# A change to a kernel

A Trainium2 kernel in raw Bass. Each change is traced through the code before it is run; then its result is given, and at the end why.

## The inputs

From the reference program:

~~~python
kernel_name = 'mk_flamingo_gated_d4_seqx_r8_5a6b1c'
~~~

The reference program's inputs, by name, type and shape:

~~~text
x: float32 [8, 56, 256]
ctx_2048: float32 [8, 1500, 256]
mask_BxS2_ik0: int32 [8, 1500]
mask_BxS2_bf1: bool [8, 1500]
g_xattn: float32 [4]
g_ffn: float32 [4]
L0_xattn_Wq: float32 [256, 256]
L0_xattn_bq: float32 [256]
L0_xattn_Wk: float32 [256, 256]
L0_xattn_bk: float32 [256]
L0_xattn_Wv: float32 [256, 256]
L0_xattn_bv: float32 [256]
L0_xattn_Wo: float32 [256, 256]
L0_xattn_bo: float32 [256]
L0_xattn_ln_gamma: float32 [256]
L0_xattn_ln_beta: float32 [256]
L0_xattn_residual_scale: float32 []
L0_ffn_w_gate_router: float32 [8, 256]
L0_ffn_w_gate_proj: float32 [8, 96, 256]
L0_ffn_w_up_proj: float32 [8, 96, 256]
L0_ffn_w_down_proj: float32 [8, 256, 96]
L1_xattn_Wq: float32 [256, 256]
L1_xattn_Wk: float32 [256, 64]
L1_xattn_Wv: float32 [256, 64]
L1_xattn_Wo: float32 [256, 256]
L1_ffn_gate_w: float32 [32, 256]
L1_ffn_Wg: float32 [32, 96, 256]
L1_ffn_Wu: float32 [32, 96, 256]
L1_ffn_Wd: float32 [32, 256, 96]
L2_xattn_Wq: float32 [256, 256]
L2_xattn_Wg: float32 [256, 256]
L2_xattn_bg: float32 [256]
L2_xattn_Wkv: float32 [512, 256]
L2_xattn_Wo: float32 [256, 256]
L2_ffn_W_router: float32 [256, 8]
L2_ffn_We_gate: float32 [8, 256, 176]
L2_ffn_We_up: float32 [8, 256, 176]
L2_ffn_We_down: float32 [8, 176, 256]
L2_ffn_Ws_gate: float32 [256, 352]
L2_ffn_Ws_up: float32 [256, 352]
L2_ffn_Ws_down: float32 [352, 256]
L3_xattn_Wq: float32 [256, 256]
L3_xattn_bq: float32 [256]
L3_xattn_Wkv: float32 [256, 512]
L3_xattn_bkv: float32 [512]
L3_xattn_Wp: float32 [256, 256]
L3_xattn_bp: float32 [256]
L3_ffn_wa: float32 [256, 16]
L3_ffn_rg: float32 [16, 256, 128]
L3_ffn_rgb: float32 [16, 128]
L3_ffn_rw1: float32 [16, 256, 128]
L3_ffn_rb1: float32 [16, 128]
L3_ffn_rw2: float32 [16, 128, 256]
L3_ffn_rb2: float32 [16, 256]
L3_ffn_sg: float32 [2, 256, 128]
L3_ffn_sgb: float32 [2, 128]
L3_ffn_sw1: float32 [2, 256, 128]
L3_ffn_sb1: float32 [2, 128]
L3_ffn_sw2: float32 [2, 128, 256]
L3_ffn_sb2: float32 [2, 256]
~~~

## The kernel

This version passes the check below. Parts that the changes do not touch are left out, as marked.

~~~python
import math
import numpy as np
import concourse.bass as bass
from concourse import mybir
from contextlib import ExitStack
FP32 = mybir.dt.float32
BF16 = mybir.dt.bfloat16
U32 = mybir.dt.uint32
I32 = mybir.dt.int32
U8 = mybir.dt.uint8
ALU = mybir.AluOpType
ACT = mybir.ActivationFunctionType
X_AXIS = mybir.AxisListType.X
XY_AXES = mybir.AxisListType.XY
B, S, D = 8, 56, 256
N_TOK = B * S
TT, NT = 112, 4
T = 1500
KP, KN = 125, 12
KC = 500
H, HD = 16, 16
# ... lines 22 to 26 left out
class Stage:
    def __init__(self, nc, name):
        self.nc, self.name, self.stack, self.semaphores = nc, name, ExitStack(), []
    def sb(self, name, shape, dt=FP32):
        return self.stack.enter_context(self.nc.sbuf_tensor(f"{self.name}_{name}", shape, dt))
    def ps(self, name, shape, dt=FP32):
        return self.stack.enter_context(self.nc.psum_tensor(f"{self.name}_{name}_ps", shape, dt))
    def sem(self, name):
        self.semaphores.append(self.stack.enter_context(self.nc.semaphore(f"{self.name}_{name}")))
        return self.semaphores[-1]
    def sems(self, name, n):
        return [self.sem(f"{name}{k}") for k in range(n)]
    def start_at_one(self, *semaphores):
        flat = list(semaphores)
        while any(isinstance(x, list) for x in flat):
            flat = [y for x in flat for y in (x if isinstance(x, list) else [x])]
        for k, x in enumerate(flat):
            (self.nc.sync, self.nc.gpsimd, self.nc.scalar, self.nc.vector)[k % 4].sem_inc(x, 1)
# ... lines 45 to 59 left out
def in_order(engine, sem, start=0):
    count = [start]
    def link(instruction):
        count[0] += 1
        instruction.then_inc(sem, 1)
        engine.wait_ge(sem, count[0])
        return count[0]
# ... lines 67 to 70 left out
        loaded, gates_raw_ready = st.sem("loaded"), st.sem("gates_raw_ready")
# ... lines 72 to 92 left out
def norm_stage(P, k):
    nc = P.nc
    with Stage(nc, f"norm{k}") as st:
# ... lines 96 to 101 left out
        dve_step, var_ready, std_ready = st.sem("dve_step"), st.sem("var_ready"), st.sem("std_ready")
# ... lines 103 to 132 left out
def ffn_stage(P, k, E, n, F, routing, weight_e, biased=False):
    nc, dram = P.nc, P.dram
    with Stage(nc, f"ffn{k}") as st:
# ... lines 136 to 166 left out
        router_done, dve_step, logits_ready = st.sem("router_done"), st.sem("dve_step"), st.sem("logits_ready")
# ... lines 168 to 221 left out
        def _(act):
# ... lines 223 to 230 left out
            with act.Fori(0, n // 2) as i:
                for s in range(2):
                    act.wait_ge(gate_done[s], i + 1)
                    act.wait_ge(h_ready[s], i + 1)
                    if biased:
                        nc.scalar.activation(act_g[:, s, :], gate_ps[s][0:F, 0:N_TOK], ACT.Gelu,
                                             bias=b_gate[:, s]).then_inc(act_ready[s], 1)
# ... lines 238 to 330 left out
def xattn0_stage(P):
    nc, dram = P.nc, P.dram
    HH = 8
    with Stage(nc, "xa0") as st:
# ... lines 335 to 339 left out
        zeros = st.sb("zeros", [KP, HH * S])
        escale, ebias = ([st.sb(f"{n}{s}", [KP, KN]) for s in range(2)] for n in ("escale", "ebias"))
        qT = st.sb("qT", [128, 2, N_TOK])
        oT = st.sb("oT", [128, 2, N_TOK])
# ... lines 344 to 351 left out
        num, den, rden, unit = (st.sb(n, [128, S]) for n in ("num", "den", "rden", "unit"))
# ... lines 353 to 359 left out
        loaded, ctx_loaded = st.sem("loaded"), st.sems("ctx_loaded", 2)
# ... lines 361 to 364 left out
        exp_done, pv_done, acc_done = st.sems("exp_done", 3), st.sems("pv_done", 3), st.sems("acc_done", 3)
        den_done, taken = st.sem("den_done"), st.sems("taken", 2)
        dve_step, scale_ready = st.sem("dve_step"), st.sems("scale_ready", 2)
# ... lines 368 to 372 left out
        PER = 9
# ... lines 374 to 388 left out
        def _(pe):
# ... lines 390 to 396 left out
            with pe.Fori(0, B // 2) as i:
                for s in range(2):
# ... lines 399 to 414 left out
                    def weigh(m):
                        h, n = m // KN, m % KN
                        pe.wait_ge(exp_done[m % 3], RU * b + m // 3 + 2)
                        if n == 0:
                            pe.wait_ge(taken[h], b + 1)
                            pe.wait_ge(proj_free[0], PER * b + PER + 1)
                            pe.wait_ge(proj_free[1], PER * b + PER + 1)
                        nc.tensor.matmul(pv_ps[h][:, 0:HH * S], v[s][:, n, h * 128:(h + 1) * 128], probs[m % 3][:],
                                         start=(n == 0), stop=(n == KN - 1)).then_inc(pv_done[m % 3], 1)
# ... lines 424 to 478 left out
        def _(act):
# ... lines 480 to 483 left out
            with act.Fori(0, B // 2) as i:
                for s in range(2):
                    b = 2 * i + s
                    act.wait_ge(att_done[s], i + 1)
                    for u in range(6):
                        h, c3 = u // 3, u % 3
                        act.wait_ge(proj_done[u % 2], PER * b + u // 2 + 1)
                        nc.scalar.activation(kT[s][:, h, c3 * KC:(c3 + 1) * KC], proj_ps[u % 2][:, 0:KC], ACT.Identity,
                                             bias=bk[:, h:h + 1]).then_inc(proj_free[u % 2], 1)
                    for m in range(M):
# ... lines 494 to 499 left out
                        nc.scalar.activation(probs[m % 3][:], clipped[m % 3][:], ACT.Exp, bias=ebias[s][:, at:at + 1],
                                             scale=escale[s][:, at:at + 1]).then_inc(exp_done[m % 3], 1)
# ... lines 502 to 504 left out
        def _(dve):
# ... lines 506 to 509 left out
            with dve.Fori(0, B // 2) as i:
                for s in range(2):
# ... lines 512 to 520 left out
                    def take(h):
                        E0 = 9 * (2 * b + h)
                        steps = [0]
                        def done(ins):
                            steps[0] += 1
                            ins.then_inc(dve_step, 1)
                            dve.wait_ge(dve_step, 2 + E0 + steps[0])
# ... lines 528 to 568 left out
def xattn1_stage(P):
    nc, dram = P.nc, P.dram
    G, HG, GD = 4, 4, 64
    R, NR = 128, 7
    KA = GD + 3
    with Stage(nc, "xa1") as st:
# ... lines 575 to 578 left out
        oT = st.sb("oT", [GD, HG, N_TOK])
# ... lines 580 to 582 left out
        qA = [st.sb(f"qA{s}", [KA, G, HG, S]) for s in range(2)]
# ... lines 584 to 586 left out
        negmax, den, rden = st.sb("negmax", [R, NR]), st.sb("den", [R, NR]), st.sb("rden", [R, NR])
# ... lines 588 to 592 left out
        loaded, ctx_loaded, keep_loaded = st.sem("loaded"), st.sems("ctx_loaded", 2), st.sems("keep_loaded", 2)
        q_done, q_ready = st.sem("q_done"), st.sem("q_ready")
        proj_done, proj_free = st.sem("proj_done"), st.sem("proj_free")
        qA_ready, mask_ready, pv_done = st.sems("qA_ready", 2), st.sems("mask_ready", 2), st.sems("pv_done", 2)
        score_done, max_done, exp_done, norm_done = (st.sem("score_done"), st.sem("max_done"), st.sem("exp_done"),
                                                     st.sem("norm_done"))
        turn_done, turn_free = st.sems("turn_done", 2), st.sems("turn_free", 2)
        rows_done, dve_step, taken, o_done = st.sem("rows_done"), st.sem("dve_step"), st.sem("taken"), st.sem("o_done")
# ... lines 601 to 603 left out
        PER = 5
# ... lines 605 to 622 left out
        def _(pe):
# ... lines 624 to 632 left out
            with pe.Fori(0, B // 2) as i:
                for s in range(2):
# ... lines 635 to 642 left out
                    for half in range(2):
                        pe.wait_ge(proj_free, PER * b + 3 + half + 1)
                        for n in range(6):
                            t0 = (half * 6 + n) * KP
# ... lines 647 to 659 left out
                    def turn_and_weigh(r):
                        pe.wait_ge(norm_done, NR * b + r + 1)
                        for q in range(QT):
# ... lines 663 to 666 left out
                            for n in range(4):
                                t0 = (q * 4 + n) * KP
# ... lines 669 to 703 left out
        def _(act):
# ... lines 705 to 707 left out
            with act.Fori(0, B // 2) as i:
                for s in range(2):
# ... lines 710 to 723 left out
                    for r in range(NR):
                        act.wait_ge(max_done, NR * b + r + 1)
                        nc.scalar.activation(probs[r % 2][:], score_ps[:, :, 0:KC], ACT.Exp, bias=negmax[:, r:r + 1],
                                             accum_out=den[:, r:r + 1]).then_inc(exp_done, 1)
# ... lines 728 to 731 left out
        def _(dve):
# ... lines 733 to 740 left out
            with dve.Fori(0, B // 2) as i:
                for s in range(2):
# ... lines 743 to 765 left out
                    dve.wait_ge(dve_step, (NR + 1) * b + NR + 1)
# ... lines 767 to 772 left out
def xattn2_stage(P):
    nc, dram = P.nc, P.dram
    with Stage(nc, "xa2") as st:
# ... lines 776 to 780 left out
        gateT, oT = st.sb("gateT", [128, 2, N_TOK]), st.sb("oT", [128, 2, N_TOK])
        ctxT = [st.sb(f"ctxT{s}", [128, KT, T]) for s in range(2)]
        RING = 3
# ... lines 784 to 786 left out
        rden = st.sb("rden", [128, 2, S])
        kv_ps = [st.ps(f"kv{r}", [128, 512]) for r in range(RING)]
        sum_ps = [st.ps(f"sum{h}", [128, 512]) for h in range(2)]
        out_ps = st.ps("out", [128, 512])
        q_ps = [st.ps(f"q{h}", [128, 512]) for h in range(2)]
        loaded, ctx_loaded = st.sem("loaded"), st.sems("ctx_loaded", 2)
        q_done, q_low, q_exp, gate_done, gate_ready = (st.sem("q_done"), st.sem("q_low"), st.sem("q_exp"),
                                                       st.sem("gate_done"), st.sem("gate_ready"))
        kv_done, low_done, relu_done, exp_done = (st.sems(n, RING) for n in ("kv_done", "low_done", "relu_done", "exp_done"))
        fk_done, used = st.sems("fk_done", RING), st.sems("used", RING)
        v_done = st.sems("v_done", RING)
        sum_done, sum_read, out_done, out_read = st.sems("sum_done", 2), st.sem("sum_read"), st.sem("out_done"), st.sem("out_read")
        dve_step, o_done, dve_q = st.sem("dve_step"), st.sem("o_done"), st.sem("dve_q")
# ... lines 800 to 815 left out
        def _(pe):
            load_wait(pe, loaded, N_LOADS)
            for w, done in ((wq, q_done), (wg, gate_done)):
                for h in range(2):
# ... lines 820 to 824 left out
                    last.then_inc(done, 1)
# ... lines 826 to 860 left out
            pe.wait_ge(out_read, B + 1)
# ... lines 862 to 867 left out
        def _(act):
            load_wait(act, loaded, N_LOADS)
            for h in range(2):
                act.wait_ge(q_low, 2 * h + 1)
                nc.scalar.activation(eq[:, h, :], lq[:, h, :], ACT.Exp).then_inc(q_exp, 1)
            for h in range(2):
                act.wait_ge(gate_done, h + 1)
                nc.scalar.activation(gateT[:, h, :], q_ps[h][:, 0:N_TOK], ACT.Sigmoid, bias=bg[:, h:h + 1]).then_inc(gate_ready, 1)
            with act.Fori(0, B // 2) as i:
                for s in range(2):
                    b = 2 * i + s
                    for n in range(KN):
# ... lines 880 to 884 left out
                        nc.scalar.activation(ek[r][:], low[r][:], ACT.Exp).then_inc(exp_done[r], 1)
        @block.vector
        def _(dve):
# ... lines 888 to 893 left out
            for h in range(2):
                dve.wait_ge(q_exp, h + 1)
                dve.wait_ge(q_low, 4)
                nc.vector.tensor_tensor(fq[:, h, :], fq[:, h, :], eq[:, h, :], ALU.add).then_inc(dve_q, 1)
            dve.wait_ge(loaded, 16 * N_LOADS)
            with dve.Fori(0, B // 2) as i:
                for s in range(2):
                    b = 2 * i + s
                    for n in range(KN):
                        r = n % RING
                        dve.wait_ge(kv_done[r], RU * b + n // RING + 1)
                        dve.wait_ge(exp_done[r], RU * b + n // RING + 1)
# ... lines 906 to 913 left out
                        dve.wait_ge(exp_done[r], RU * b + n // RING + 2)
                        nc.vector.tensor_tensor(fk[r][:], pos[r][:], ek[r][:], ALU.add).then_inc(fk_done[r], 1)
# ... lines 916 to 923 left out
                    nc.vector.tensor_scalar(rden[:], view[:, :, 1, :], 1e-6, None, ALU.add).then_inc(dve_step, 1)
                    dve.wait_ge(dve_step, 3 * b + 1)
                    nc.vector.reciprocal(rden[:], rden[:]).then_inc(dve_step, 1)
                    dve.wait_ge(dve_step, 3 * b + 2)
                    nc.vector.tensor_tensor(rden[:], view[:, :, 0, :], rden[:], ALU.mult).then_inc(dve_step, 1)
                    dve.wait_ge(dve_step, 3 * b + 3)
# ... lines 930 to 936 left out
ROUND = 12582912.0
def xattn3_stage(P):
    nc = P.nc
    P.kT_dram = nc.dram_tensor("k_parts", (3, D, B, T), BF16).ap()
    P.qT_dram = nc.dram_tensor("q_parts", (3, D, N_TOK), BF16).ap()
    with Stage(nc, "xa3") as keep:
        values = keep.sb("values", [128, B * KN * D])
        P.v32 = values[0:KP].rearrange("p (n d) -> p n d", d=D)
        halves = values[0:KP].bitcast(BF16).rearrange("p (a n) -> p a n", a=4)
        P.v8 = values[0:KP].bitcast(BF16)[:, 0:B * KN * D].rearrange("p (n d) -> p n d", d=D)
        P.vpad = [halves[:, 2 + s, :].rearrange("p (n d) -> p n d", d=128) for s in range(2)]
        P.v_scale = keep.sb("v_scale", [128, 2])
        P.oT = keep.sb("oT", [128, 2, N_TOK])
        P.rden = keep.sb("rden", [TT, NT, H])
# ... lines 951 to 954 left out
def xattn3_keys(P):
    nc, dram = P.nc, P.dram
    KE = KP + 1
    with Stage(nc, "xa3k") as st:
        wkv, bkv = st.sb("wkv", [128, KT, 2 * D]), st.sb("bkv", [128, 2 * D])
        ident16 = st.sb("ident16", [128, 128], BF16)
# ... lines 961 to 963 left out
        scale, inv = ([st.sb(f"{n}{s}", [KP, KN, H]) for s in range(2)] for n in ("scale", "inv"))
        part = [st.sb(f"part{x}", [KP, KN, D], BF16) for x in range(3)]
        turned = [st.sb(f"turned{r}", [128, T], BF16) for r in range(2)]
        RING = 3
# ... lines 968 to 970 left out
        loaded, ctx_loaded, ident_ready = st.sem("loaded"), st.sems("ctx_loaded", 2), st.sem("ident_ready")
        kv_done, kv_read = st.sems("kv_done", RING), st.sems("kv_read", RING)
        dve_step = st.sem("dve_step")
        ints_ready, khat_done = st.sems("ints_ready", 2), st.sems("khat_done", 2)
        part_done = [st.sems(f"part{x}_done", 2) for x in range(3)]
        part_turned = [st.sems(f"part{x}_turned", 2) for x in range(3)]
        rest_done = [st.sems(f"rest{x}_done", 2) for x in range(2)]
        turn_done, copied, stored = st.sems("turn_done", 2), st.sems("copied", 2), st.sems("stored", 2)
# ... lines 979 to 1018 left out
        def _(pool):
            with pool.Fori(0, B // 2) as i:
                for s in range(2):
                    pool.wait_ge(ints_ready[s], i + 2)
                    nc.gpsimd.tensor_tensor(by_head(kb[s][:]), by_head(ints[:]), wide(scale[s][:]), ALU.mult).then_inc(khat_done[s], 1)
                for s in range(2):
                    pool.wait_ge(part_done[1][s], i + 2)
                    nc.gpsimd.tensor_tensor(kb[s][:], kb[s][:], part[1][:], ALU.subtract).then_inc(rest_done[1][s], 1)
        @block.scalar
        def _(act):
            with act.Fori(0, B // 2) as i:
                for s in range(2):
                    b = 2 * i + s
                    for x, source in enumerate((khat_done, rest_done[0], rest_done[1])):
# ... lines 1033 to 1036 left out
                        nc.scalar.activation(part[x][:], kb[s][:], ACT.Copy).then_inc(part_done[x][s], 1)
                        for h in range(2):
                            act.wait_ge(turn_done[h], 3 * b + x + 2)
                            act.wait_ge(stored[h], 16 * (3 * b + x) + 1)
                            nc.scalar.activation(turned[h][:].rearrange("p (a n t) -> p a n t", a=2, n=6),
                                                 turn_ps[h][:, :, 0:6 * KE].rearrange("p a (n t) -> p a n t", t=KE)[:, :, :, 0:KP], ACT.Copy).then_inc(copied[h], 1)
# ... lines 1043 to 1045 left out
            for h in range(2):
                act.wait_ge(stored[h], 16 * 3 * B + 1)
        @block.vector
        def _(dve):
            dve.wait_ge(loaded, 32)
            nc.vector.tensor_copy(ident16[:], P.ident[:]).then_inc(ident_ready, 1)
            with dve.Fori(0, B // 2) as i:
                for s in range(2):
# ... lines 1054 to 1062 left out
                    steps = [0]
                    def done(ins):
                        steps[0] += 1
                        ins.then_inc(dve_step, 1)
                        dve.wait_ge(dve_step, 4 * b + steps[0])
# ... lines 1068 to 1073 left out
                    nc.vector.tensor_scalar(ints[:], ints[:], ROUND, -ROUND, ALU.add, ALU.add).then_inc(ints_ready[s], 1)
                for s in range(2):
                    dve.wait_ge(part_done[0][s], i + 2)
                    nc.vector.tensor_tensor(kb[s][:], kb[s][:], part[0][:], ALU.subtract).then_inc(rest_done[0][s], 1)
def xattn3_values_queries(P):
    nc, dram = P.nc, P.dram
    with Stage(nc, "xa3q") as st:
# ... lines 1081 to 1085 left out
        scale, inv = st.sb("scale", [TT, NT, H]), st.sb("inv", [TT, NT, H])
        part = [st.sb(f"part{x}", [TT, NT, D], BF16) for x in range(3)]
        ident16 = st.sb("ident16", [128, 128], BF16)
        partT = st.sb("partT", [128, 3, 2, N_TOK], BF16)
        q_ps = st.ps("q_ps", [128, NT, D])
        vt_ps, row_ps = st.ps("vt", [128, 512]), st.ps("row", [128, 512])
        turn_ps = [st.ps(f"turn{r}", [128, 1024], BF16) for r in range(2)]
        loaded, q_done, vmax_done, vt_done = st.sem("loaded"), st.sem("q_done"), st.sem("vmax_done"), st.sem("vt_done")
        diag_done, row_done, dve_step = st.sem("diag_done"), st.sem("row_done"), st.sem("dve_step")
# ... lines 1095 to 1097 left out
        def _(sp):
            sp.dma_start(wq[:], dram["x3_wq"].rearrange("(c p) n -> p c n", p=128)).then_inc(loaded, 16)
            sp.dma_start(bq[:], dram["x3_bq"]).then_inc(loaded, 16)
            for x in range(3):
                sp.wait_ge(copied, 2 * x + 2)
                sp.dma_start(P.qT_dram[x].rearrange("(h p) t -> p h t", p=128), partT[:, x]).then_inc(stored, 16)
            sp.wait_ge(stored, 48)
        @block.tensor
        def _(pe):
# ... lines 1107 to 1113 left out
            for x in range(3):
                for h in range(2):
# ... lines 1116 to 1118 left out
                    for j in range(NT):
                        last = nc.tensor.transpose(turn_ps[k % 2][:, j * TT:(j + 1) * TT], part[x][:, j, h * 128:(h + 1) * 128],
                                                   ident16[0:TT, 0:TT])
# ... lines 1122 to 1131 left out
        def _(act):
            for k in range(6):
                act.wait_ge(turn_done, k + 1)
                nc.scalar.activation(partT[:, k // 2, k % 2, :], turn_ps[k % 2][:, 0:N_TOK], ACT.Copy).then_inc(copied, 1)
        @block.vector
        def _(dve):
            link = in_order(dve, dve_step)
            load_wait(dve, loaded, 2)
            nc.vector.tensor_copy(ident16[:], P.ident[:])
            dve.wait_ge(q_done, 1)
            link(nc.vector.tensor_tensor(q[:], q_ps[0:TT], bq[0:TT, :].unsqueeze(1).broadcast_to([TT, NT, D]), ALU.add))
            link(nc.vector.tensor_scalar(q[:], q[:], 0.25, None, ALU.mult))
            def groups(t):
                return t.rearrange("p j (h e) -> p (j h) e", e=HD)
            def wide(t):
                return t.rearrange("p j h -> p (j h)").unsqueeze(2).broadcast_to([TT, NT * H, HD])
            link(nc.vector.tensor_reduce(scale[:].rearrange("p j h -> p (j h)"), groups(q[:]), X_AXIS, ALU.max, apply_absolute_value=True))
            link(nc.vector.tensor_scalar(scale[:], scale[:], 1.0 / 127.0, 1e-8, ALU.mult, ALU.max))
            link(nc.vector.reciprocal(inv[:], scale[:]))
            link(nc.vector.tensor_tensor(groups(qi[:]), groups(q[:]), wide(inv[:]), ALU.mult))
            link(nc.vector.tensor_scalar(qi[:], qi[:], ROUND, -ROUND, ALU.add, ALU.add))
            link(nc.vector.tensor_tensor(groups(q[:]), groups(qi[:]), wide(scale[:]), ALU.mult))
            for x in range(2):
                link(nc.vector.tensor_copy(part[x][:], q[:]))
                link(nc.vector.tensor_tensor(q[:], q[:], part[x][:], ALU.subtract))
            nc.vector.tensor_copy(part[2][:], q[:]).then_inc(parts_done, 1)
            nc.vector.tensor_reduce(vmax[:], P.v32.rearrange("p n d -> p d n"), X_AXIS, ALU.max, apply_absolute_value=True)\
                .then_inc(vmax_done, 1)
            dve.wait_ge(vt_done, 1)
            link(nc.vector.tensor_reduce(P.v_scale[:], vt_ps[:, 0:2 * KP].rearrange("p (h t) -> p h t", h=2), X_AXIS, ALU.max))
            link(nc.vector.tensor_scalar(P.v_scale[:], P.v_scale[:], 1.0 / 127.0, 1e-8, ALU.mult, ALU.max))
            link(nc.vector.reciprocal(vinv[:], P.v_scale[:]))
            for h in range(2):
                last = nc.vector.tensor_scalar(vdiag[:, h, :], P.ident[:], vinv[:, h:h + 1], None, ALU.mult)
            last.then_inc(diag_done, 1)
            dve.wait_ge(row_done, 1)
            link(nc.vector.tensor_copy(vinv_row[:], row_ps[0:KP, 0:D]))
            for b in range(B):
# ... lines 1170 to 1189 stand in the diff
        negmax, esum = st.sb("negmax", [TT, NT, NC]), st.sb("esum", [TT, NT, NC])
        diff, corr = st.sb("diff", [TT, NT, NC]), st.sb("corr", [TT, NT, NC])
        negm, m_rest = st.sb("negm", [TT, NT]), st.sb("m_rest", [TT, NT])
# ... lines 1193 to 1351 stand in the diff
        wp, bp = st.sb("wp", [128, 2, D]), st.sb("bp", [128, D])
        wide = st.sb("wide", [TT, NT, D])
        delta = st.sb("delta", [TT, NT, D])
        turn_ps = [st.ps(f"turn{h}", [128, 512]) for h in range(2)]
        o_ps = st.ps("o", [128, NT, D])
        loaded, wide_done, turn_done, oT_ready, o_done = (
            st.sem(n) for n in ("loaded", "wide_done", "turn_done", "oT_ready", "o_done"))
        dve_step = st.sem("dve_step")
        block = st.block()
        @block.sync
        def _(sp):
            sp.dma_start(wp[:], dram["x3_wp"].rearrange("(c p) n -> p c n", p=128)).then_inc(loaded, 16)
            sp.dma_start(bp[:], dram["x3_bp"]).then_inc(loaded, 16)
        @block.tensor
        def _(pe):
            pe.wait_ge(wide_done, 1)
            for h in range(2):
                for j in range(NT):
                    last = nc.tensor.transpose(turn_ps[h][:, j * TT:(j + 1) * TT], wide[:, j, h * 128:(h + 1) * 128],
                                               P.ident[0:TT, 0:TT])
                last.then_inc(turn_done, 1)
            load_wait(pe, loaded, 2)
            pe.wait_ge(oT_ready, 2)
            for j in range(NT):
                for h in range(2):
                    last = nc.tensor.matmul(o_ps[0:TT, j, :], P.oT[:, h, j * TT:(j + 1) * TT], wp[:, h, :],
                                            start=(h == 0), stop=(h == 1))
            last.then_inc(o_done, 1)
        @block.vector
        def _(dve):
            link = in_order(dve, dve_step)
            nc.vector.tensor_copy(wide[:].rearrange("p j (h e) -> p (j h) e", e=HD),
                                  P.rden[:].rearrange("p j h -> p (j h)").unsqueeze(2).broadcast_to([TT, NT * H, HD])).then_inc(wide_done, 1)
            for h in range(2):
                dve.wait_ge(turn_done, h + 1)
                nc.vector.tensor_tensor(P.oT[:, h, :], P.oT[:, h, :], turn_ps[h][:, 0:N_TOK], ALU.mult).then_inc(oT_ready, 1)
            dve.wait_ge(o_done, 1)
            link(nc.vector.tensor_tensor(delta[:], o_ps[0:TT], bp[0:TT, :].unsqueeze(1).broadcast_to([TT, NT, D]), ALU.add))
            nc.vector.scalar_tensor_tensor(P.x[:], delta[:], P.gates[0:TT, 3:4], P.x[:], ALU.mult, ALU.add)
# ... lines 1391 to 1399 left out
    P = Program(nc, dram, out)
    with ExitStack() as stack:
        def sb(name, shape, dt=FP32):
            return stack.enter_context(nc.sbuf_tensor("s_" + name, shape, dt))
        P.x, P.xn = sb("x", [TT, NT, D]), sb("xn", [TT, NT, D])
        P.xnT = sb("xnT", [128, KT, N_TOK])
        P.ident, P.ones = sb("ident", [128, 128]), sb("ones", [128, 128])
        P.head_mask, P.iota = sb("head_mask", [128, 8]), sb("iota", [128, 32])
        P.gates = sb("gates", [128, 9])
# ... lines 1409 to 1426 left out
def laid_out(i):
# ... lines 1428 to 1430 left out
    def rows(a):
        return np.broadcast_to(a, (128, a.size))
    def halves(a):
        return a.reshape(2, 128).T
# ... lines 1435 to 1438 left out
    d["head_mask"] = (p[:, None] // HD == np.arange(8)[None]).astype(np.float32)
# ... lines 1440 to 1502 left out
~~~

## The check

Each version is built for the chip and then run in the instruction-level simulator with its race detector on. The run must end, and the outputs must be finite and agree with the reference within bounds. A version can fail by a data race, a semaphore race, a deadlock, NaN or inf, wrong values, a read of memory that it has not written, or a refusal by the build. The simulator fills memory that was never written with NaN and refuses most reads of bytes that still belong to an earlier tile. The race detector takes semaphore waits and drains, with what follows from them, as order. Queue order serves between TensorE's matmuls and transposes, except in the row-tile case below; on another engine it does not order a compute instruction's write after an earlier compute instruction's read, whatever the distance. It also counts as data races, when nothing orders them, two engines on one PSUM bank and 32-partition quadrant, reads included; two matmuls from different row tiles of one tiling mode into one bank and quadrant; and two Pool instructions in which different Q7 cores both read or both write the same 16 partitions, the cores being counted from each operand's start partition. A wait on an engine's compute instruction covers its earlier compute instructions. Most reads of SBUF or PSUM bytes last written under another tensor's name are refused, padding included.

## Change 1, to the kernel above

~~~diff
--- before.py
+++ after.py
@@ -1170,20 +1170,33 @@
                 link(nc.vector.tensor_tensor(vscaled[0][:], P.v32[:, b * KN:(b + 1) * KN, :],
                                              vinv_row[:].unsqueeze(1).broadcast_to([KP, KN, D]), ALU.mult))
                 link(nc.vector.tensor_scalar(P.v8[:, b * KN:(b + 1) * KN, :], vscaled[0][:], ROUND, -ROUND, ALU.add, ALU.add))
+def attend_order(span, *streams):
+    return [(name, k) for _, name, k in sorted((first + k * step, name, k) for name, count, first, step in streams for k in range(count))
+            if span is None or k < span]
 def xattn3_attend(P):
     nc, dram = P.nc, P.dram
     NK = B * KN
-    CHUNK = 3 * KC
-    NA, NC = NT * (B * T // CHUNK), B * T // CHUNK
+    CHUNK = 2 * KC
+    NC = B * T // CHUNK
+    NA = NT * NC
     NG = NK // 3
-    PER = (NA + NG) // 2
+    PER_A, PER_G = NA // 2, NG // 2
+    QUARTERS = 4
+    GQ = NG // QUARTERS
     QROWS, MROWS = 6 * HD, 3
     K_PART, Q_PART = (0, 0, 0, 1, 1, 2), (0, 1, 2, 0, 1, 0)
+    A_FIRST, A_STEP = 2.0, 27.0 / NA
+    PE_ORDER = [("first", NA, A_FIRST - 1.7, A_STEP), ("keys", NG, 2 - 0.8, 1.0), ("weigh", NG, 2 - 0.7, 1.0),
+                ("turn", 1, 30.5, 1.0)]
+    ACT_ORDER = [("first", NA, A_FIRST, A_STEP), ("exp", NG, 0.0, 1.0), ("rows", 1, 30.6, 1.0), ("corr", 1, 30.7, 1.0)]
+    DVE_ORDER = [("first", NA, A_FIRST - 0.9, A_STEP), ("round", NG, 0.9, 1.0), ("split", 1, 29.5, 1.0),
+                 ("den", 1, 31.5, 1.0)]
     with Stage(nc, "xa3a") as st:
         kS = [st.sb(f"kS{s}", [QROWS + MROWS, B * T], BF16) for s in range(2)]
-        qS = [st.sb(f"qS{s}", [QROWS + MROWS, N_TOK], BF16) for s in range(2)]
+        qA = [st.sb(f"qA{s}", [QROWS, N_TOK], BF16) for s in range(2)]
+        qB = [st.sb(f"qB{s}", [QROWS + MROWS, N_TOK], BF16) for s in range(2)]
         vpad = P.vpad
-        zeros = st.sb("zeros", [KP, N_TOK], BF16)
+        zeros, ones16 = st.sb("zeros", [KP, N_TOK], BF16), st.sb("ones16", [KP, HD], BF16)
         ident16 = st.sb("ident16", [128, 128], BF16)
         e = [st.sb(f"e{r}", [KP, 3, N_TOK]) for r in range(2)]
         r8 = [st.sb(f"r8{r}", [KP, 3, N_TOK], BF16) for r in range(2)]
@@ -1193,159 +1206,242 @@
         m_parts = st.sb("m_parts", [TT, NT, MROWS], BF16)
         den, rden_h = st.sb("den", [TT, NT]), st.sb("rden_h", [TT, NT])
         ln255 = st.sb("ln255", [128, 1])
-        ring = [st.ps(f"ring{p}", [128, 3, 512]) for p in range(2)]
-        misc_ps = st.ps("misc", [128, 1024], BF16)
+        first_ps = [st.ps(f"first{p}", [128, 2, 512]) for p in range(2)]
+        keys_ps = st.ps("keys", [128, 3, 512])
         out_ps = st.ps("out", [128, 512])
-        prep, head_loaded, head_done, vpad_ready = st.sem("prep"), st.sems("head_loaded", 2), st.sems("head_done", 2), st.sems("vpad_ready", 2)
-        mm_done, exp_done = st.sems("mm_done", 2), st.sems("exp_done", 2)
-        max_done, split_done, mT_done, m_ready = st.sem("max_done"), st.sem("split_done"), st.sem("mT_done"), st.sem("m_ready")
-        diff_done, corr_done, rden_done = st.sem("diff_done"), st.sem("corr_done"), st.sem("rden_done")
+        mT_ps = first_ps[0][QROWS:QROWS + MROWS, 0, :].bitcast(BF16)
+        prep, vpad_ready = st.sem("prep"), st.sems("vpad_ready", 2)
+        qA_loaded, qB_loaded = st.sems("qA_loaded", 2), st.sems("qB_loaded", 2)
+        k_loaded = [st.sems(f"k_loaded{s}_", QUARTERS) for s in range(2)]
+        first_scored, first_summed, max_done = st.sems("first_scored", 2), st.sems("first_summed", 2), st.sem("max_done")
+        keys_scored, keys_exp = st.sem("keys_scored"), st.sem("keys_exp")
+        split_done, mT_done, m_ready = st.sem("split_done"), st.sem("mT_done"), st.sem("m_ready")
+        diff_done, corr_done = st.sem("diff_done"), st.sem("corr_done")
         round_done, pv_done = st.sems("round_done", 2), st.sems("pv_done", 2)
         dve_step, half_done, half_read = st.sem("dve_step"), st.sem("half_done"), st.sem("half_read")
         pool_step = st.sem("pool_step")
-        st.start_at_one(head_done, exp_done, round_done, pv_done)
+        st.start_at_one(first_summed, keys_exp, round_done, pv_done)
         block = st.block()
         @block.sync
         def _(sp):
-            for half in range(2):
-                with sp.Fori(0, 4) as i:
-                    for s in range(2):
-                        sp.wait_ge(head_done[s], 4 * half + i + 1)
-                        row = (8 * half + 2 * i + s) * HD
-                        for g in range(6):
-                            sp.dma_start(qS[s][g * HD:(g + 1) * HD, :], P.qT_dram[Q_PART[g], bass.ds(row, HD), :]).then_inc(head_loaded[s], 16)
-                            sp.dma_start(kS[s][g * HD:(g + 1) * HD, :].rearrange("p (b t) -> p b t", b=B),
-                                         P.kT_dram[K_PART[g], bass.ds(row, HD), :, :]).then_inc(head_loaded[s], 16)
+            def load_queries(t, loaded, row):
+                for g in range(6):
+                    sp.dma_start(t[g * HD:(g + 1) * HD, :], P.qT_dram[Q_PART[g], bass.ds(row, HD), :]).then_inc(loaded, 16)
+            def load_keys(s, quarter, row):
+                b0, nb = quarter * B // QUARTERS, B // QUARTERS
+                for g in range(6):
+                    sp.dma_start(kS[s][g * HD:(g + 1) * HD, b0 * T:(b0 + nb) * T].rearrange("p (b t) -> p b t", b=nb),
+                                 P.kT_dram[K_PART[g], bass.ds(row, HD), b0:b0 + nb, :]).then_inc(k_loaded[s][quarter], 16)
+            for s in range(2):
+                load_queries(qA[s], qA_loaded[s], s * HD)
+                for quarter in range(QUARTERS):
+                    load_keys(s, quarter, s * HD)
+                load_queries(qB[s], qB_loaded[s], s * HD)
+            with sp.Fori(0, H // 2 - 1) as i:
+                for s in range(2):
+                    h = 2 * i + s
+                    sp.wait_ge(first_scored[1], PER_A * h + PER_A)
+                    load_queries(qA[s], qA_loaded[s], (h + 2) * HD)
+                    for quarter in range(QUARTERS):
+                        sp.wait_ge(keys_scored, NG * h + GQ * (quarter + 1))
+                        load_keys(s, quarter, (h + 2) * HD)
+                    load_queries(qB[s], qB_loaded[s], (h + 2) * HD)
         @block.gpsimd
         def _(pool):
             link = in_order(pool, pool_step)
+            ones_wide = ones16[:].unsqueeze(1).broadcast_to([KP, NK, HD])
+            link(nc.gpsimd.memset(ones16[:], 1.0))
+            for s in range(2):
+                link(nc.gpsimd.memset(kS[s][QROWS:QROWS + MROWS, :], 1.0))
+            link(nc.gpsimd.memset(zeros[:], 0.0))
+            link(nc.gpsimd.memset(ln255[:], math.log(255.0)))
             for s in range(2):
                 link(nc.gpsimd.memset(vpad[s], 0.0))
-                link(nc.gpsimd.memset(kS[s][QROWS:QROWS + MROWS, :], 1.0))
-            link(nc.gpsimd.memset(zeros[:], 0.0))
-            nc.gpsimd.memset(ln255[:], math.log(255.0)).then_inc(prep, 1)
+            nc.gpsimd.memset(negmax[:], 0.0).then_inc(prep, 1)
+            for s in range(2):
+                nc.gpsimd.tensor_tensor(vpad[s][:, :, s * HD:(s + 1) * HD], P.v8[:, :, s * HD:(s + 1) * HD], ones_wide, ALU.mult)\
+                    .then_inc(vpad_ready[s], 1)
+            with pool.Fori(0, H // 2 - 1) as i:
+                for s in range(2):
+                    h = 2 * i + s
+                    pool.wait_ge(pv_done[1], PER_G * h + PER_G + 1)
+                    nc.gpsimd.tensor_tensor(vpad[s][:, :, bass.ds(i % 4 * (2 * HD) + s * HD, HD)], P.v8[:, :, 0:HD], P.v8[:, :, 0:HD],
+                                            ALU.subtract).then_inc(pool_step, 1)
+                    pool.wait_ge(pool_step, 7 + h + 1)
+                    nc.gpsimd.tensor_tensor(vpad[s][:, :, bass.ds((i + 1) % 4 * (2 * HD) + s * HD, HD)], P.v8[:, :, bass.ds((h + 2) * HD, HD)],
+                                            ones_wide, ALU.mult).then_inc(vpad_ready[s], 1)
         @block.tensor
         def _(pe):
+            def first(h, s, hs, a):
+                p, c, j = a % 2, a // NT, a % NT
+                if a == 0:
+                    pe.wait_ge(qA_loaded[s], 96 * hs + 96)
+                if a % (NA // QUARTERS) == 0:
+                    pe.wait_ge(k_loaded[s][a // (NA // QUARTERS)], 96 * hs + 96)
+                pe.wait_ge(first_summed[p], PER_A * h + a // 2 + 1)
+                for k in range(2):
+                    t0 = c * CHUNK + k * KC
+                    last = nc.tensor.matmul(first_ps[p][0:TT, k, 0:KC], qA[s][0:QROWS, j * TT:(j + 1) * TT],
+                                            kS[s][0:QROWS, t0:t0 + KC], start=True, stop=True)
+                last.then_inc(first_scored[p], 1)
+            def turn(h):
+                pe.wait_ge(split_done, h + 1)
+                pe.wait_ge(first_summed[0], PER_A * h + PER_A + 1)
+                for j in range(NT):
+                    last = nc.tensor.transpose(mT_ps[:, j * TT:(j + 1) * TT], m_parts[:, j, :], ident16[0:TT, 0:TT])
+                last.then_inc(mT_done, 1)
+            def keys(h, s, hs, g):
+                if g == 0:
+                    pe.wait_ge(m_ready, h + 1)
+                    pe.wait_ge(qB_loaded[s], 96 * hs + 96)
+                pe.wait_ge(keys_exp, NG * h + g + 1)
+                for k in range(3):
+                    t0 = (3 * g + k) * KP
+                    last = nc.tensor.matmul(keys_ps[0:KP, k, 0:N_TOK], kS[s][:, t0:t0 + KP], qB[s][:], start=True, stop=True)
+                last.then_inc(keys_scored, 1)
+            def weigh(h, s, hs, g):
+                if g == 0:
+                    pe.wait_ge(vpad_ready[s], hs + 1)
+                pe.wait_ge(round_done[g % 2], PER_G * h + g // 2 + 2)
+                for k in range(3):
+                    last = nc.tensor.matmul(out_ps[:, 0:N_TOK], vpad[s][:, 3 * g + k, :], r8[g % 2][:, k, :],
+                                            start=False, stop=False, skip_group_check=True)
+                last.then_inc(pv_done[g % 2], 1)
+            def head(i, s, more=True):
+                h = 2 * i + s
+                following = (h + 1, 1 - s, i + s)
+                for what, k in attend_order(None, *PE_ORDER):
+                    if what == "first" and more:
+                        first(*following, k)
+                    elif what == "turn" and more:
+                        turn(h + 1)
+                    elif what == "keys" and k + 2 < NG:
+                        keys(h, s, i, k + 2)
+                    elif what == "keys" and more:
+                        keys(*following, k + 2 - NG)
+                    elif what == "weigh":
+                        weigh(h, s, i, k)
             pe.wait_ge(prep, 2)
+            for a in range(NA):
+                first(0, 0, 0, a)
+            turn(0)
+            for g in range(2):
+                keys(0, 0, 0, g)
             for half in range(2):
                 if half:
                     pe.wait_ge(half_read, 1)
                 nc.tensor.matmul(out_ps[:, 0:N_TOK], zeros[:, 0:128], zeros[:], start=True, stop=False, skip_group_check=True)
-                with pe.Fori(0, 4) as i:
+                with pe.Fori(4 * half, 4 + 3 * half) as i:
                     for s in range(2):
-                        h = 8 * half + 2 * i + s
-                        hs = 4 * half + i
-                        pe.wait_ge(head_loaded[s], 192 * hs + 192)
-                        for a in range(NA):
-                            p, j, c = a % 2, a // NC, a % NC
-                            pe.wait_ge(exp_done[p], PER * h + a // 2 + 1)
-                            for k in range(3):
-                                t0 = c * CHUNK + k * KC
-                                last = nc.tensor.matmul(ring[p][0:TT, k, 0:KC], qS[s][0:QROWS, j * TT:(j + 1) * TT],
-                                                        kS[s][0:QROWS, t0:t0 + KC], start=True, stop=True)
-                            last.then_inc(mm_done[p], 1)
-                        pe.wait_ge(split_done, h + 1)
-                        for j in range(NT):
-                            last = nc.tensor.transpose(misc_ps[QROWS:QROWS + MROWS, j * TT:(j + 1) * TT], m_parts[:, j, :],
-                                                       ident16[0:TT, 0:TT])
-                        last.then_inc(mT_done, 1)
-                        pe.wait_ge(m_ready, h + 1)
-                        def weigh(g):
-                            pe.wait_ge(round_done[g % 2], NG // 2 * h + g // 2 + 2)
-                            if g == 0:
-                                pe.wait_ge(vpad_ready[s], hs + 1)
-                            for k in range(3):
-                                last = nc.tensor.matmul(out_ps[:, 0:N_TOK], vpad[s][:, 3 * g + k, :], r8[g % 2][:, k, :],
-                                                        start=False, stop=False, skip_group_check=True)
-                            last.then_inc(pv_done[g % 2] if g < NG - 1 else head_done[s], 1)
-                        for g in range(NG):
-                            p = g % 2
-                            pe.wait_ge(exp_done[p], PER * h + NA // 2 + g // 2 + 1)
-                            for k in range(3):
-                                t0 = (3 * g + k) * KP
-                                last = nc.tensor.matmul(ring[p][0:KP, k, 0:N_TOK], kS[s][:, t0:t0 + KP], qS[s][:], start=True, stop=True)
-                            last.then_inc(mm_done[p], 1)
-                            if g >= 2:
-                                weigh(g - 2)
-                        weigh(NG - 2)
-                        weigh(NG - 1)
+                        head(i, s)
+                if half:
+                    head(H // 2 - 1, 0)
+                    head(H // 2 - 1, 1, more=False)
                 nc.tensor.matmul(out_ps[:, 0:N_TOK], zeros[:, 0:128], zeros[:], start=False, stop=True, skip_group_check=True)\
                     .then_inc(half_done, 1)
         @block.scalar
         def _(act):
+            def first(h, a):
+                p, c, j = a % 2, a // NT, a % NT
+                act.wait_ge(max_done, NA * h + a + 1)
+                nc.scalar.activation(first_ps[p][0:TT, :, 0:KC], first_ps[p][0:TT, :, 0:KC], ACT.Exp,
+                                     bias=negmax[:, j, c:c + 1], accum_out=esum[:, j, c:c + 1]).then_inc(first_summed[p], 1)
+            def rows(h, s):
+                act.wait_ge(mT_done, h + 1)
+                nc.scalar.activation(qB[s][QROWS:QROWS + MROWS, :], mT_ps[:, 0:N_TOK], ACT.Copy).then_inc(m_ready, 1)
+            def correction(h):
+                act.wait_ge(diff_done, h + 1)
+                nc.scalar.activation(corr[:], diff[:], ACT.Exp).then_inc(corr_done, 1)
+            def exponential(h, g):
+                act.wait_ge(keys_scored, NG * h + g + 1)
+                act.wait_ge(round_done[g % 2], PER_G * h + g // 2 + 1)
+                nc.scalar.activation(e[g % 2][:], keys_ps[0:KP, :, 0:N_TOK], ACT.Exp, bias=ln255[0:KP, :]).then_inc(keys_exp, 1)
+            def head(i, s, more=True):
+                h = 2 * i + s
+                for what, k in attend_order(None, *ACT_ORDER):
+                    if what == "exp":
+                        exponential(h, k)
+                    elif what == "first" and more:
+                        first(h + 1, k)
+                    elif what == "rows" and more:
+                        rows(h + 1, 1 - s)
+                    elif what == "corr" and more:
+                        correction(h + 1)
             act.wait_ge(prep, 2)
+            for a in range(NA):
+                first(0, a)
+            rows(0, 0)
+            correction(0)
             for half in range(2):
-                with act.Fori(0, 4) as i:
+                with act.Fori(4 * half, 4 + 3 * half) as i:
                     for s in range(2):
-                        h = 8 * half + 2 * i + s
-                        for a in range(NA):
-                            p, j, c = a % 2, a // NC, a % NC
-                            act.wait_ge(max_done, NA * h + a + 1)
-                            nc.scalar.activation(ring[p][0:TT, :, 0:KC], ring[p][0:TT, :, 0:KC], ACT.Exp,
-                                                 bias=negmax[:, j, c:c + 1], accum_out=esum[:, j, c:c + 1]).then_inc(exp_done[p], 1)
-                        act.wait_ge(mT_done, h + 1)
-                        nc.scalar.activation(qS[s][QROWS:QROWS + MROWS, :], misc_ps[QROWS:QROWS + MROWS, 0:N_TOK], ACT.Copy)\
-                            .then_inc(m_ready, 1)
-                        for g in range(NG):
-                            p = g % 2
-                            act.wait_ge(mm_done[p], PER * h + NA // 2 + g // 2 + 1)
-                            act.wait_ge(round_done[p], NG // 2 * h + g // 2 + 1)
-                            nc.scalar.activation(e[p][:], ring[p][0:KP, :, 0:N_TOK], ACT.Exp, bias=ln255[0:KP, :]).then_inc(exp_done[p], 1)
-                            if g == 1:
-                                act.wait_ge(diff_done, h + 1)
-                                nc.scalar.activation(corr[:], diff[:], ACT.Exp).then_inc(corr_done, 1)
+                        head(i, s)
+                if half:
+                    head(H // 2 - 1, 0)
+                    head(H // 2 - 1, 1, more=False)
                 act.wait_ge(half_done, half + 1)
                 nc.scalar.activation(P.oT[:, half, :], out_ps[:, 0:N_TOK], ACT.Copy, scale=P.v_scale[:, half:half + 1]).then_inc(half_read, 1)
         @block.vector
         def _(dve):
+            def first(h, a):
+                p, c, j = a % 2, a // NT, a % NT
+                dve.wait_ge(first_scored[p], PER_A * h + a // 2 + 1)
+                nc.vector.tensor_reduce(negmax[:, j, c:c + 1], first_ps[p][0:TT, :, 0:KC], XY_AXES, ALU.max, negate=True)\
+                    .then_inc(max_done, 1)
+            def split(h):
+                steps = [0]
+                def done(ins):
+                    steps[0] += 1
+                    ins.then_inc(dve_step, 1)
+                    dve.wait_ge(dve_step, 8 * h + steps[0])
+                dve.wait_ge(max_done, NA * h + NA)
+                done(nc.vector.tensor_reduce(negm[:], negmax[:], X_AXIS, ALU.min))
+                done(nc.vector.tensor_copy(m_parts[:, :, 0], negm[:]))
+                done(nc.vector.tensor_tensor(m_rest[:], negm[:], m_parts[:, :, 0], ALU.subtract))
+                done(nc.vector.tensor_copy(m_parts[:, :, 1], m_rest[:]))
+                done(nc.vector.tensor_tensor(m_rest[:], m_rest[:], m_parts[:, :, 1], ALU.subtract))
+                nc.vector.tensor_copy(m_parts[:, :, 2], m_rest[:]).then_inc(split_done, 1)
+                nc.vector.tensor_tensor(diff[:], negm[:].unsqueeze(2).broadcast_to([TT, NT, NC]), negmax[:], ALU.subtract)\
+                    .then_inc(diff_done, 1)
+            def denominators(h):
+                steps = [5]
+                def done(ins):
+                    steps[0] += 1
+                    ins.then_inc(dve_step, 1)
+                    dve.wait_ge(dve_step, 8 * h + steps[0])
+                dve.wait_ge(corr_done, h + 1)
+                done(nc.vector.tensor_tensor(corr[:], corr[:], esum[:], ALU.mult))
+                done(nc.vector.tensor_reduce(den[:], corr[:], X_AXIS, ALU.add))
+                done(nc.vector.reciprocal(rden_h[:], den[:]))
+                nc.vector.tensor_scalar(P.rden[:, :, bass.ds(h, 1)].rearrange("p j o -> p (j o)"), rden_h[:], 1.0 / 255.0, None, ALU.mult)
+            def rounded(h, g):
+                dve.wait_ge(keys_exp, NG * h + g + 2)
+                dve.wait_ge(pv_done[g % 2], PER_G * h + g // 2 + 1)
+                nc.vector.tensor_scalar(r8[g % 2][:], e[g % 2][:], ROUND, -ROUND, ALU.add, ALU.add).then_inc(round_done[g % 2], 1)
+            def head(i, s, more=True):
+                h = 2 * i + s
+                for what, k in attend_order(None, *DVE_ORDER):
+                    if what == "round":
+                        rounded(h, k)
+                    elif what == "first" and more:
+                        first(h + 1, k)
+                    elif what == "split" and more:
+                        split(h + 1)
+                    elif what == "den" and more:
+                        denominators(h + 1)
             nc.vector.tensor_copy(ident16[:], P.ident[:]).then_inc(prep, 1)
             dve.wait_ge(prep, 2)
+            for a in range(NA):
+                first(0, a)
+            split(0)
+            denominators(0)
             for half in range(2):
-                with dve.Fori(0, 4) as i:
+                with dve.Fori(4 * half, 4 + 3 * half) as i:
                     for s in range(2):
-                        h = 8 * half + 2 * i + s
-                        hs = 4 * half + i
-                        dve.wait_ge(head_done[s], hs + 1)
-                        steps = [0]
-                        def done(ins):
-                            steps[0] += 1
-                            ins.then_inc(dve_step, 1)
-                            dve.wait_ge(dve_step, 9 * h + steps[0])
-                        done(nc.vector.tensor_scalar(vpad[s][:, :, bass.ds((i + 3) % 4 * (2 * HD) + s * HD, HD)], P.v8[:, :, 0:HD], 0.0, None,
-                                                     ALU.mult))
-                        nc.vector.tensor_scalar(vpad[s][:, :, bass.ds((2 * i + s) * HD, HD)], P.v8[:, :, bass.ds(h * HD, HD)],
-                                                1.0, None, ALU.mult).then_inc(vpad_ready[s], 1)
-                        for a in range(NA):
-                            p, j, c = a % 2, a // NC, a % NC
-                            dve.wait_ge(mm_done[p], PER * h + a // 2 + 1)
-                            nc.vector.tensor_reduce(negmax[:, j, c:c + 1], ring[p][0:TT, :, 0:KC], XY_AXES, ALU.max, negate=True)\
-                                .then_inc(max_done, 1)
-                        dve.wait_ge(max_done, NA * h + NA)
-                        done(nc.vector.tensor_reduce(negm[:], negmax[:], X_AXIS, ALU.min))
-                        done(nc.vector.tensor_copy(m_parts[:, :, 0], negm[:]))
-                        done(nc.vector.tensor_tensor(m_rest[:], negm[:], m_parts[:, :, 0], ALU.subtract))
-                        done(nc.vector.tensor_copy(m_parts[:, :, 1], m_rest[:]))
-                        done(nc.vector.tensor_tensor(m_rest[:], m_rest[:], m_parts[:, :, 1], ALU.subtract))
-                        nc.vector.tensor_copy(m_parts[:, :, 2], m_rest[:]).then_inc(split_done, 1)
-                        nc.vector.tensor_tensor(diff[:], negm[:].unsqueeze(2).broadcast_to([TT, NT, NC]), negmax[:], ALU.subtract)\
-                            .then_inc(diff_done, 1)
-                        for g in range(NG):
-                            p = g % 2
-                            dve.wait_ge(exp_done[p], PER * h + NA // 2 + g // 2 + 2)
-                            if g // 2:
-                                dve.wait_ge(pv_done[p], (NG // 2 - p) * h + g // 2 + 1)
-                            elif p == 0:
-                                dve.wait_ge(pv_done[0], NG // 2 * h + 1)
-                            else:
-                                dve.wait_ge(head_done[1 - s], hs + s + 1)
-                            nc.vector.tensor_scalar(r8[p][:], e[p][:], ROUND, -ROUND, ALU.add, ALU.add).then_inc(round_done[p], 1)
-                            if g == 2:
-                                dve.wait_ge(corr_done, h + 1)
-                                done(nc.vector.tensor_tensor(corr[:], corr[:], esum[:], ALU.mult))
-                                done(nc.vector.tensor_reduce(den[:], corr[:], X_AXIS, ALU.add))
-                                done(nc.vector.reciprocal(rden_h[:], den[:]))
-                                nc.vector.tensor_scalar(P.rden[:, :, bass.ds(h, 1)].rearrange("p j o -> p (j o)"), rden_h[:], 1.0 / 255.0, None,
-                                                        ALU.mult)
+                        head(i, s)
+                if half:
+                    head(H // 2 - 1, 0)
+                    head(H // 2 - 1, 1, more=False)
 def xattn3_out(P):
     nc, dram = P.nc, P.dram
     with Stage(nc, "xa3o") as st:
~~~

### Trace

1. Hunks in the diff's order.
 - Helper `attend_order`: sorts (time, name, k).
 - Constants: CHUNK=1000, NC=12, NA=48, NG=32, PER_A=24, PER_G=16, GQ=8, A_STEP=0.5625, plus three order lists.
 - SBUF: qS becomes qA (96 rows) and qB (99 rows); ones16 is new; negmax, esum, diff and corr grow with NC.
 - PSUM: ring and misc become first_ps (2×2 banks), keys_ps (3), out_ps (1); mT_ps lies inside first_ps[0].
 - Semaphores: new loads, first_*, keys_*; head_done and rden_done go.
 - sync: preloads two heads, then reloads per quarter. gpsimd: memsets, and the vpad building that vector did before.
 - tensor, scalar, vector: software-pipelined heads, with Fori(0,4), then Fori(4,7) plus two unrolled heads.

2. Space. PSUM is 4+3+1 = 8 banks, which is all eight. In SBUF the growth is about 1.8 KiB for qA/qB, 32 bytes for ones16 and under 1 KiB of small tiles; the full total cannot be formed from the printed lines.

3. Loads. Does a reload overwrite bytes still in use? qA[s] waits `first_scored[1] >= 24h+24`, the last first-pass matmul of head h (a=47, p=1). A kS quarter waits `keys_scored >= 32h+8(q+1)`; 8 groups × 375 keys = 3000 = two batches, which matches a%12==0 (3 chunks of 1000). qB follows quarter 3's wait, at 32h+32. Each load semaphore gets 6×16 = 96 per head, and the next 96 follow matmuls that come after the PE wait on the previous 96. `following = (h + 1, 1 - s, i + s)` gives hs=i for s=0 and i+1 for s=1, as needed. These close.

4. Pool. The linked memsets bring pool_step to 7 (ones16, two kS, zeros, ln255, two vpad); the loop waits 7+h+1, so 8 at h=0. vpad[s] is changed only after `pv_done[1] >= 16h+17`, all of head h's weighs. Columns: head 6 sits at 96, and head 8 goes to (3+1)%4 = 0. ones16, kS rows 96-98 and vpad are written before use. The memsets with different start partitions are separated by link waits. SBUF operands are legal for Pool.

5. Ring counts in the steady state.
 - `keys` g waits keys_exp >= 32h+g+1; the semaphore starts at 1, so exp g-1 must be complete (one keys_ps buffer).
 - `exponential` g needs keys g and round g-2.
 - `rounded` g needs exp g and weigh g-2.
 - `weigh` g needs round g.
 - `first` a on PE needs the sum of a-2.
 Shifting PE times by 0.6: first a on PE is at 0.9+0.5625a, and ACT's a-2 is at 0.875+0.5625a. Key g is at g-0.2, exp at g, round at g+0.9, weigh at g+1.9. All edges go forward, so within a head there is no cycle.

6. End of a head: turn, rows, correction. PE before turn (30.5) issues keys up to g=31 (30.2) and weigh 29 (30.3); these need exp 30 and round 29, both before ACT's rows (30.6) and DVE's round 30. rows then needs mT_done. `keys(*following, 0)` at 31.2 needs m_ready and exp 31, and comes later. This closes.

7. mT_ps shares bank 0 of first_ps[0], quadrant 3. `turn` waits `first_summed[0] >= 24h+25`, so every sum on that buffer is over. The next `first` writing it comes after keys(following, 0) waits m_ready, so rows has read it. No bank conflict is left there; the Trainium skill's PSUM page asks for separation by bank and quadrant, and these waits give it.

8. Small tiles. esum of the next head is written after max_done, an increment by a DVE instruction after denominators. negmax is rewritten after DVE's corr_done wait, which covers ACT's earlier bias reads and, through diff_done, the diff read. m_parts is rewritten after corr_done, and ACT had waited mT_done before it. dve_step takes 5+3 = 8 per head, matching `8 * h`. rden_h is covered by the dve_step waits of the next split.

9. The head-to-head handover: key 1 of the next head. In `head`, k=31 gives `keys(*following, k + 2 - NG)`, that is keys(h+1, g=1), which waits keys_exp >= 32(h+1)+2. That needs exp(h+1, 0), and ACT issues it as the first item of its next head. First trip: PE's prologue keys(0,…,1) waits for 2; ACT, after rows and correction, runs exp(0,0) and makes it 2. Middle trip, h=3: PE waits 32·4+2 = 130; ACT moves straight from head 3 to head 4 and posts exp(4,0), value 1+128+1 = 130. Both pass.

10. The same handover at the half boundary, h=7 (i=3, s=1, in Fori(0,4)): does anything stand between ACT's heads 7 and 8? `more` is True, so PE issues keys(8, 0, 4, 1), with `pe.wait_ge(keys_exp, NG * h + g + 1)` = 32·8+1+1 = 258. ACT by the end of its first loop has done 8·32 = 256 exps, so the value is 257. ACT's next lines are `act.wait_ge(half_done, half + 1)` and the copy of out_ps; exp(8,0) sits in its second Fori. half_done is incremented by PE's closing zeros matmul, after head(3,1), behind the wait for 258, and also behind weigh 31 (32.3, after 32.2).

11. Could another instruction bring keys_exp to 258? Only `exponential` increments it, apart from start_at_one. `first(8, …)`, rows and correction on ACT increment other semaphores. PE's stream is in order, so half_done cannot overtake the wait. PE waits for ACT, ACT waits for PE: a cycle.

12. Remaining places. The second half ends with head(7,1,more=False), which skips the following keys, so no such cycle stands there. DVE stops in round(8,0) waiting on exp(8,0); Pool and sync stop behind PE.

13. Weighing. Counts, buffers and banks close for heads 0 to 7, with no race seen before the boundary. The boundary cycle is certain on every schedule: PE at 258 against 257, ACT on half_done. The forecast is a deadlock at the end of the first half.

Verdict before the run: it deadlocks (chance of passing: 3 in 100).

### Result

The version deadlocked.

~~~text
DeadlockException: Deadlock detected!
simulate(): machine quiescent with 18 timeline(s) still parked — deadlock:
  Core 0: ACT waits for PE, PE waits for ACT.
  The program has branches, so an instruction said to be still to come may never run.
  Core 0: ACT is stuck at I-10946 (Activation, kernel.py:1383): xa3a_half_done (Sem241) is 0 and must be >= 1. PE I-8213 (Matmult, kernel.py:1340) would add 1, but comes 8 instructions after I-8204, where PE is stuck; 1 more instruction would add to it.
  Core 0: PE is stuck at I-8204 (Matmult, kernel.py:1300): xa3a_keys_exp (Sem222) is 257 and must be >= 258. ACT I-10964 (Activation, kernel.py:1358) would a
~~~

## Trying a fix

Steps 10 and 11 found it: the message's PE wait, `xa3a_keys_exp` 257 against 258, is `keys(8, 0, 4, 1)`; its ACT wait, `xa3a_half_done` 0 against 1, is the copy standing before `exponential(8, 0)`. The message is cut after that.

~~~diff
--- before.py
+++ after.py
@@ -1187,5 +1187,5 @@
     K_PART, Q_PART = (0, 0, 0, 1, 1, 2), (0, 1, 2, 0, 1, 0)
     A_FIRST, A_STEP = 2.0, 27.0 / NA
-    PE_ORDER = [("first", NA, A_FIRST - 1.7, A_STEP), ("keys", NG, 2 - 0.8, 1.0), ("weigh", NG, 2 - 0.7, 1.0),
+    PE_ORDER = [("first", NA, A_FIRST - 1.7, A_STEP), ("keys", NG, 1 - 0.8, 1.0), ("weigh", NG, 2 - 0.7, 1.0),
                 ("turn", 1, 30.5, 1.0)]
     ACT_ORDER = [("first", NA, A_FIRST, A_STEP), ("exp", NG, 0.0, 1.0), ("rows", 1, 30.6, 1.0), ("corr", 1, 30.7, 1.0)]
@@ -1316,8 +1316,8 @@
                     elif what == "turn" and more:
                         turn(h + 1)
-                    elif what == "keys" and k + 2 < NG:
-                        keys(h, s, i, k + 2)
+                    elif what == "keys" and k + 1 < NG:
+                        keys(h, s, i, k + 1)
                     elif what == "keys" and more:
-                        keys(*following, k + 2 - NG)
+                        keys(*following, k + 1 - NG)
                     elif what == "weigh":
                         weigh(h, s, i, k)
@@ -1326,6 +1326,5 @@
                 first(0, 0, 0, a)
             turn(0)
-            for g in range(2):
-                keys(0, 0, 0, g)
+            keys(0, 0, 0, 0)
             for half in range(2):
                 if half:
~~~

Only group 0 of the next head now precedes the closing matmul, and its wait is for 257, which ACT has posted. Group g keeps its time g - 0.8; group 1 moves behind weigh 31 and to 0.2 in its own head. The prologue gives one group, so each head still has 32. `turn` at 30.5 still precedes the `m_ready` wait at 31.2. The remaining risk is a fault in the second half, which has not run. Chance of passing: 88 in 100.

The patched version passed the check.

The pass confirms that the cycle is gone and that the second half, the forecast's remaining risk, runs and agrees with the reference; the patched version was not run on a chip. The patch cures the fault and adds no wait. It gives up one group of lookahead: group 1 now follows weigh 31. Another place: peel head 7 and issue group 1 of head 8 after PE's `half_read` wait; that form was not run.

## Why change 1 failed

The deciding rule comes from the code: each engine's waits block its later instructions, so nothing ahead of PE's closing matmul may need an exponential that ACT has queued behind `half_done`. Before the change, PE issued no keys of the next head before that matmul, and all the ending head's exponentials stood before ACT's wait. The same counts would hang a chip (not run there).

The trace in hindsight. The trace's forecast was right, and steps 10 and 11 decided it. Step 12's side effects also recount: Pool waits for `pv_done[1]` at 129, which head 7's last weigh would give, and sync passes on to head 8's first key quarter, which waits for 264. Step 2 left the SBUF total open because lines are left out; the runs settle that the build accepted it. The patched version keeps the forward edges of step 5, since only the point at which a head's group 1 is issued moves.

To carry over. When a loop is software-pipelined across a drain point, check for each engine whether anything issued before the drain's increment waits, directly or through a further engine, on work that another engine has queued behind its wait for that drain, and count the semaphore at that boundary rather than only in a middle trip.
